# A change to a kernel

A Trainium2 kernel in raw Bass. Each change is traced through the code before it is run; then its result is given, and at the end why.

## The inputs

The reference program's inputs, by name, type and shape:

~~~text
x: float32 [2, 512, 128]
ctx_1024: float32 [2, 32, 128]
mask_BxSxS2_bf0: bool [2, 512, 32]
mask_BxS2_bf0: bool [2, 32]
mask_Bx1xSxS2_if1: int32 [2, 1, 512, 32]
L0_attn_qkv_w: float32 [384, 128]
L0_attn_qkv_b: float32 [384]
L0_attn_proj_w: float32 [128, 128]
L0_attn_proj_b: float32 [128]
L0_xattn_Wq: float32 [128, 128]
L0_xattn_bq: float32 [128]
L0_xattn_Wk: float32 [128, 128]
L0_xattn_bk: float32 [128]
L0_xattn_Wv: float32 [128, 128]
L0_xattn_bv: float32 [128]
L0_xattn_Wo: float32 [128, 128]
L0_xattn_bo: float32 [128]
L0_ffn_w1: float32 [512, 128]
L0_ffn_b1: float32 [512]
L0_ffn_w2: float32 [128, 512]
L0_ffn_b2: float32 [128]
L1_attn_Wq: float32 [128, 128]
L1_attn_Wk: float32 [128, 128]
L1_attn_Wv: float32 [128, 128]
L1_attn_Wo: float32 [128, 128]
L1_attn_bo: float32 [128]
L1_xattn_Wv: float32 [128, 128]
L1_xattn_Wk: float32 [128, 128]
L1_xattn_Wq: float32 [128, 128]
L1_xattn_Wo: float32 [128, 128]
L1_xattn_bo: float32 [128]
L1_ffn_W1: float32 [512, 128]
L1_ffn_b1: float32 [512]
L1_ffn_W2: float32 [128, 512]
L1_ffn_b2: float32 [128]
~~~

## The kernel

This version passes the check below. Parts that the changes do not touch are left out, as marked.

~~~python
from contextlib import ExitStack
import numpy as np
import concourse.bass as bass
from concourse import mybir
from concourse.alu_op_type import AluOpType as ALU
F32 = mybir.dt.float32
BF16 = mybir.dt.bfloat16
U8 = mybir.dt.uint8
I32 = mybir.dt.int32
ACT = mybir.ActivationFunctionType
AX = mybir.AxisListType
RMAX = bass.bass_isa.ReduceOp.max
RADD = bass.bass_isa.ReduceOp.add
B, S, D, H, S2, F = 2, 512, 128, 16, 32, 512
HD = D // H
P = 128
NT = B * S // P
TB = S // P
# ... lines 19 to 24 stand in the diff
_c = 0
for _n, _w in (("qkv", 384), ("proj", D), ("xq0", D), ("xk0", D), ("xv0", D), ("xo0", D), ("aq", D), ("ak", D),
# ... lines 27 to 31 left out
C_COLS = 4 + FC
R_AT = {}
_c = 0
for _n, _w in (("qkv_b", 384), ("xbv", D), ("res0", D), ("res1", D), ("res2", D), ("res3", D), ("res4", D), ("res5", D), ("g_b1", F)):
    R_AT[_n] = (_c, _c + _w)
    _c += _w
# ... lines 38 to 44 stand in the diff
K_COLS = _c
def constants():
    k = np.zeros((P, K_COLS), np.float32)
    p = np.arange(P)
    def put(name, a):
        k[:, K_AT[name][0]:K_AT[name][1]] = a.reshape(P, -1)
# ... lines 51 to 63 stand in the diff
    for j in range(4):
        v[:, j, :D] = (p[None, :] // HD == 4 * j + p[:, None] // S2)
        v[:, j, D:] = (np.arange(H)[None, :] == 4 * j + p[:, None] // S2)
# ... lines 67 to 72 stand in the diff
ITEMS = ([(1, 0, h) for h in range(H)] + [(p, b, h) for h in range(H) for p, b in ((2, 0), (1, 1))]
         + [(2, 1, h) for h in range(H)])
def build(nc, x, xT, wT, cols, rows, consts, ctxT, w1, w2, g1, g2, m0, m1, out):
    ctx = ExitStack()
    with ctx:
        def sb(name, shape, dt=F32):
            return ctx.enter_context(nc.sbuf_tensor(name, shape, dt))
        names = {}
        def sem(name):
            if name not in names:
# ... lines 83 to 88 stand in the diff
        C = sb("C", [P, C_COLS])
        R = sb("R", [P, R_COLS])
        K = sb("K", [P, K_COLS])
        XT = [sb(f"XT{i}", [P, T]) for i in range(2)]
        X = [sb(f"X{i}", [P, NT, D]) for i in range(2)]
# ... lines 94 to 96 left out
        mv = sb("mv", [P, NT, 2])
        rstd = sb("rstd", [P, NT])
        half = sb("half", [P, NT])
        varp = sb("varp", [P, NT])
        ATT = sb("ATT", [P, NT, D])
        ATTT = sb("ATTT", [P, T])
        identB = sb("identB", [P, P], BF16)
        causalB = sb("causalB", [P, P], BF16)
        causalTB = sb("causalTB", [P, P], BF16)
        repB = sb("repB", [S2, H * S2], BF16)
# ... lines 107 to 117 stand in the diff
        den = sb("den", [P, B, 2, TB * H])
        sums = sb("sums", [P, B, 2])
# ... lines 120 to 123 left out
        fa = sb("fa", [P, B, TB * H])
# ... lines 125 to 135 left out
        mpad = mwords[:, :].bitcast(U8)[:, T:T + B]
        padf = sb("padf", [S2, B])
        mraw1 = sb("mraw1", [S2, T], I32)
# ... lines 139 to 158 stand in the diff
        gsum = sb("gsum", [P, 2])
# ... lines 160 to 169 stand in the diff
        sc1 = sb("sc1", [P, FC])
        isc1 = sb("isc1", [P, FC])
# ... lines 172 to 179 left out
        def k(name):
            return K[:, K_AT[name][0]:K_AT[name][1]]
        def tile(t, n=P):
            return slice(t * n, (t + 1) * n)
        def heads(a):
            return a.unsqueeze(2).to_broadcast([P, a.shape[1], HD])
        def split(a, n):
            return a.rearrange("p (a b) -> p a b", b=n)
        block = ctx.enter_context(nc.Block())
        @block.sync
        def _(sp):
            sp.dma_start(XT[0][:, :], xT).then_inc(sem("xT_loaded"), 16)
            sp.dma_start(w("qkv"), wT[:, 0:384]).then_inc(sem("qkv_loaded"), 16)
            sp.dma_start(C[:, :], cols).then_inc(sem("cols_loaded"), 16)
            sp.dma_start(R[:, :], rows.partition_broadcast(P)).then_inc(sem("rows_loaded"), 16)
            sp.dma_start(K[:, :], consts).then_inc(sem("consts_loaded"), 16)
            sp.dma_start(X[0][:, :, :], x.rearrange("b (t p) d -> p (b t) d", p=P)).then_inc(sem("x_loaded"), 16)
            sp.dma_start(W[:, 384:W_COLS], wT[:, 384:W_COLS]).then_inc(sem("w_loaded"), 16)
            sp.dma_start(CT[:, :], ctxT).then_inc(sem("ctx_loaded"), 16)
            sp.dma_start(mwords[:, :], m0).then_inc(sem("m0_loaded"), 16)
            sp.dma_start(mraw1[:, :], m1).then_inc(sem("m1_loaded"), 16)
            for n, a in (("w1n", w1), ("w2n", w2), ("g1n", g1), ("g2n", g2)):
# ... lines 202 to 208 stand in the diff
        def _(pool):
            chain = [0]
            def step(ins):
                chain[0] += 1
                ins.then_inc(sem("pool_step"), 1)
# ... lines 214 to 220 stand in the diff
            nc.gpsimd.tensor_copy(identB[:, :], k("ident")).then_inc(sem("identB_ready"), 1)
            nc.gpsimd.tensor_copy(causalB[:, :], k("causal"))
            nc.gpsimd.tensor_copy(causalTB[:, :], k("causalT")).then_inc(sem("causal_ready"), 1)
            nc.gpsimd.tensor_copy(repB[:, :], k("rep")[0:S2, :]).then_inc(sem("rep_ready"), 1)
            pool.wait_ge(sem("rows_loaded"), 16)
            pool.wait_ge(sem("x_loaded"), 16)
            nc.gpsimd.tensor_tensor(XB[:, :, :], X[0][:, :, :], row("res0").unsqueeze(1).to_broadcast([P, NT, D]),
                                    ALU.add).then_inc(sem("xb_ready"), 1)
# ... lines 229 to 235 left out
            for b in range(B):
                sl = slice(b * S, (b + 1) * S)
                step(nc.gpsimd.tensor_scalar(mf[:, sl], mraw0[:, sl], padf[:, b:b + 1], NEG, ALU.add, ALU.mult))
            step(nc.gpsimd.tensor_copy(MB[:, 0, :], mf[:, :]))
            step(nc.gpsimd.tensor_scalar(mf[:, :], mraw1[:, :], 0.0, -1e20, ALU.is_equal, ALU.mult))
# ... lines 241 to 251 stand in the diff
            pool.wait_ge(sem("half_set"), 1)
            ln_pool(0)
# ... lines 254 to 256 left out
                nc.gpsimd.partition_all_reduce(gall[:, n:n + 1], gsum[:, n:n + 1], P, RADD).then_inc(sem("gall_ready"), 1)
            pool.wait_ge(sem("xmax_ready"), 1)
# ... lines 259 to 293 stand in the diff
                nc.scalar.activation(xk[:, n, :], ps[:, 7, n * 64:n * 64 + 64], ACT.Identity,
                                     bias=C[:, 3:4] if n == 0 else 0.0).then_inc(sem("xk_ready"), 1)
# ... lines 296 to 301 left out
            for b in range(B):
                act.wait_ge(sem("qkv_biased"), TB * (b + 1))
                sl = QKV[:, b * TB:(b + 1) * TB, 0:2 * D]
                nc.scalar.activation(sl, sl, ACT.Sigmoid).then_inc(sem("fqk_tok"), 1)
            act.wait_ge(sem("eps_set"), 1)
            for b in range(B):
                act.wait_ge(sem("con_psum"), b + 1)
                nc.scalar.activation(fa[:, b, :], ps[:, b, 0:TB * H], ACT.Sigmoid,
                                     bias=eps1[:, 0:1]).then_inc(sem("alloc_ready"), 1)
# ... lines 311 to 318 left out
            for n in range(FC * B):
                j, b = n // B, n % B
                act.wait_ge(sem("fh_psum"), n + 1)
                nc.scalar.activation(HH[:, j * T + b * S:j * T + (b + 1) * S], bank(n % 4), ACT.Relu,
# ... lines 323 to 336 stand in the diff
                    at = 3 * (n % 2)
                    nc.scalar.activation(PE_[:, done % 2, :], ps[:, at:at + 3, :].rearrange("p a b -> p (a b)")[:, 0:HEADW],
                                         ACT.Exp, scale=SCALE).then_inc(sem("aexp_ready"), 1)
# ... lines 340 to 345 left out
            nc.scalar.copy(XQT[:, :], bank(4).bitcast(BF16)).then_inc(sem("gxT_ready"), 1)
            for t in range(NT + 1):
                if t < NT:
                    act.wait_ge(sem("gh_biased"), t + 1)
                    sl = HH[:, t * F:(t + 1) * F]
                    nc.scalar.activation(sl, sl, ACT.Gelu).then_inc(sem("gh_ready"), 1)
                if t >= 1:
# ... lines 353 to 356 left out
                    nc.scalar.copy(HQT[:, u % 2, :], bank(4 + u % 2).bitcast(BF16)[:, 0:F]).then_inc(sem("ghT_ready"), 1)
        @block.vector
        def _(dve):
            chain = [0]
            def step(ins):
                chain[0] += 1
                ins.then_inc(sem("dve_step"), 1)
                dve.wait_ge(sem("dve_step"), chain[0])
            def layer_norm(l, residual):
                dst = X[(l + 1) % 2]
                for b in range(B):
                    for t in range(b * TB, (b + 1) * TB):
                        residual(t)
# ... lines 370 to 407 stand in the diff
                    step(nc.vector.tensor_reduce(wam[:, at:at + FC], split(WN[n][:, :], D), AX.X, ALU.max,
                                                 apply_absolute_value=True))
                    c = FC
# ... lines 411 to 415 left out
                for j in range(c):
                    sl = slice(j * F // c, (j + 1) * F // c)
                    step(nc.vector.tensor_scalar(wtmp[:, sl], WN[n][:, sl], winv[:, at + j:at + j + 1], ROUND, ALU.mult, ALU.add))
                nc.vector.tensor_scalar(WQ[n][:, :], wtmp[:, :], ROUND, None, ALU.subtract).then_inc(sem(n + "_quantised"), 1)
# ... lines 420 to 427 left out
            for n in range(2):
                for b in range(B):
                    dve.wait_ge(sem("xv_psum"), 2 * B)
                    src = ps[:, 6, tile(2 * n + b)]
# ... lines 432 to 439 left out
            for t in range(NT):
                dve.wait_ge(sem("qkv_psum"), t + 1)
                nc.vector.tensor_tensor(QKV[:, t, :], ps[:, 4 + t % 4, 0:3 * D], row("qkv_b"), ALU.add).then_inc(sem("qkv_biased"), 1)
            for b in range(B):
                dve.wait_ge(sem("fqk_ready"), b + 1)
                sl = slice(b * S, (b + 1) * S)
                nc.vector.tensor_scalar(QE[:, sl], QT[:, sl], 1e-6, None, ALU.add)
                nc.vector.tensor_scalar(KE[:, sl], KT[:, sl], 1e-6, None, ALU.add)
                nc.vector.tensor_scalar(wden[:, b, 0, :], k("head16"), ksum[:, b:b + 1], None, ALU.mult)
                step(nc.vector.tensor_scalar(wden[:, b, 1, :], k("head16"), qsum[:, b:b + 1], None, ALU.mult))
                nc.vector.scalar_tensor_tensor(wden[:, b, :, :], k("head16").unsqueeze(1).to_broadcast([P, 2, H]), 1e-6,
                                               wden[:, b, :, :], ALU.mult, ALU.add).then_inc(sem("wden_ready"), 1)
# ... lines 452 to 458 left out
                    step(nc.vector.tensor_tensor(wcon[:, b, a, :], ps[:, 2 + b, tile(a, H)], k("head16"), ALU.mult))
                    step(nc.vector.tensor_reduce(sums[:, b, a:a + 1], wcon[:, b, a, :], AX.X, ALU.add))
                    step(nc.vector.tensor_scalar(sums[:, b, a:a + 1], sums[:, b, a:a + 1], 1e-6, None, ALU.add))
                    last = nc.vector.tensor_scalar(wcon[:, b, a, :], k("head16"), sums[:, b, a:a + 1], None, ALU.mult)
# ... lines 463 to 475 left out
            for b in range(B):
                dve.wait_ge(sem("kv_psum"), b + 1)
                nc.vector.tensor_tensor(kvm[:, b, :], ps[:, 4 + b, 0:D], k("headblk"), ALU.mult).then_inc(sem("kvm_ready"), 1)
                step(nc.vector.reciprocal(zr[:, b, :], ps[:, 4 + b, D:D + H]))
                dve.wait_ge(sem("alloc_ready"), b + 1)
                step(nc.vector.scalar_tensor_tensor(fa[:, b, :], fa[:, b, :], float(S), den[:, b, 0, :], ALU.mult, ALU.mult))
                step(nc.vector.tensor_tensor(split(fa[:, b, :], H), split(fa[:, b, :], H),
                                             zr[:, b, :].unsqueeze(1).to_broadcast([P, TB, H]), ALU.mult))
# ... lines 484 to 490 stand in the diff
            quantise_int8("w1n", True, 0)
            quantise_int8("w2n", False, FC)
            for n, g in enumerate(("g1n", "g2n")):
# ... lines 494 to 496 left out
            for n, g in enumerate(("g1n", "g2n")):
# ... lines 498 to 501 left out
                step(nc.vector.tensor_scalar(wtmp[:, :], wtmp[:, :], -1.0, ROUND, ALU.max, ALU.add))
                step(nc.vector.tensor_scalar(WQ[g][:, :], wtmp[:, :], ROUND, None, ALU.subtract))
                nc.vector.tensor_copy(WQ[g][:, 0:2], WQ[g][:, 0:2]).then_inc(sem(g + "_quantised"), 1)
# ... lines 505 to 517 stand in the diff
            step(nc.vector.reciprocal(isc1[:, :], sc1[:, :]))
            step(nc.vector.tensor_tensor(bq1[:, :], C[:, 4:4 + FC], isc1[:, :], ALU.mult))
            step(nc.vector.tensor_scalar(bq1[:, :], bq1[:, :], ROUND, ROUND, ALU.add, ALU.subtract))
# ... lines 521 to 531 left out
            for j in range(FC):
                sl = slice(j * T, (j + 1) * T)
                step(nc.vector.tensor_scalar(HH[:, sl], HH[:, sl], fs[:, 7:8], ROUND, ALU.mult, ALU.add))
                nc.vector.tensor_scalar(HQ[:, sl], HH[:, sl], ROUND, 255.0, ALU.subtract, ALU.min).then_inc(sem("hq_ready"), 1)
# ... lines 536 to 539 left out
            step(nc.vector.tensor_scalar(brow[:, :], brow[:, :], ROUND, ROUND, ALU.add, ALU.subtract))
# ... lines 541 to 579 stand in the diff
            cross(4, 1)
            layer_norm(4, attn_residual(4, 4))
# ... lines 582 to 588 stand in the diff
            step(nc.vector.tensor_scalar(tsc[:, 0, :], tsc[:, 0, :], ws[:, 5:6], None, ALU.mult))
            for t in range(NT):
                last = nc.vector.tensor_scalar(xqf[:, tile(t)], X[1][:, t, :], tsc[:, 1, t:t + 1], ROUND, ALU.mult, ALU.add)
            step(last)
            nc.vector.tensor_scalar(XQ[:, :], xqf[:, :], ROUND, 127.0, ALU.subtract, ALU.min).then_inc(sem("gx_ready"), 1)
            for t in range(NT + 1):
                if t < NT:
                    dve.wait_ge(sem("gh_psum"), t + 1)
                    nc.vector.scalar_tensor_tensor(HH[:, t * F:(t + 1) * F], bank(t % 4), tsc[:, 0, t:t + 1], row("g_b1"),
                                                   ALU.mult, ALU.add).then_inc(sem("gh_biased"), 1)
# ... lines 599 to 616 left out
        def _(pe):
            mm = nc.tensor.matmul
            def project(dst, name, src, b):
# ... lines 620 to 669 stand in the diff
                mm(ps[:, 7, n * 64:n * 64 + 64], w(f"xk{n}"), CT[:, :], start=True, stop=True).then_inc(sem("xk_psum"), 1)
# ... lines 671 to 683 left out
            for t in range(NT):
                if t >= 4:
                    pe.wait_ge(sem("qkv_biased"), t - 3)
                mm(ps[:, 4 + t % 4, 0:3 * D], XT[0][:, tile(t)], w("qkv"), start=True, stop=True).then_inc(sem("qkv_psum"), 1)
# ... lines 688 to 710 left out
            pe.wait_ge(sem("qkv_biased"), NT)
# ... lines 712 to 734 left out
            for n, g in enumerate(("w1n", "w2n", "g1n", "g2n")):
                pe.wait_ge(sem(g + "_quantised"), 1)
                for j in range(FC):
                    last = nc.tensor.transpose(bank(n).bitcast(BF16)[:, tile(j)], WQ[g][:, tile(j)], identB[:, :])
                last.then_inc(sem("wT_psum"), 1)
            pe.wait_ge(sem("wT_ready"), 4)
            pe.wait_ge(sem("xq_ready"), 1)
            for n in range(FC * B):
                j, b = n // B, n % B
                if n >= 4:
                    pe.wait_ge(sem("fh_ready"), n - 3)
                mm(bank(n % 4), WQT["w1n"][:, tile(j)], XQT[:, b * S:(b + 1) * S], start=True, stop=True).then_inc(sem("fh_psum"), 1)
            mm(ps[:, 4, 0:D], ws[:, FC:FC + 1].to_broadcast([P, P]), k("ident"), start=True, stop=True).then_inc(sem("srow_psum"), 1)
            pe.wait_ge(sem("hq_ready"), FC)
            for b in range(B):
                for i in range(TB):
                    t = b * TB + i
# ... lines 752 to 768 stand in the diff
            count = {1: 0, 2: 0}
            freed = []
            pending = []
            def weigh(b, h, c):
                pe.wait_ge(sem("aexp_ready"), c + 1)
                for i in range(TB):
                    o = ps[:, 6 + i // 2, ((i % 2) * H + h) * (HD + 1):((i % 2) * H + h + 1) * (HD + 1)]
                    for kt in range(i + 1):
                        at = COL2[kt] + (i - kt) * P
                        last = mm(o, PE_[:, c % 2, at:at + P], VA[:, b * TB + kt, h, :], start=(kt == 0), stop=(kt == i))
                last.then_inc(sem("pv_done"), 1)
            for n, (pas, b, h) in enumerate(ITEMS):
                if pas == 2 and h == 0:
# ... lines 782 to 812 stand in the diff
                freed.append(("max_ready" if pas == 1 else "aexp_ready", count[pas]))
# ... lines 814 to 828 left out
            for t in range(NT + 2):
                if t < NT:
                    if t >= 4:
                        pe.wait_ge(sem("gh_biased"), t - 3)
                    mm(bank(t % 4), XQT[:, tile(t)], WQT["g1n"][:, :], start=True, stop=True).then_inc(sem("gh_psum"), 1)
# ... lines 834 to 846 left out
                        last = mm(bank(6 + u // TB)[:, tile(u % TB)], HQT[:, u % 2, tile(j)], WQT["g2n"][:, tile(j)],
                                  start=(j == 0), stop=(j == FC - 1))
# ... lines 849 to 883 left out
~~~

## The check

Each version is built for the chip and then run in the instruction-level simulator with its race detector on. The run must end, and the outputs must be finite and agree with the reference within bounds. A version can fail by a data race, a semaphore race, a deadlock, NaN or inf, wrong values, a read of memory that it has not written, or a refusal by the build. The simulator fills memory that was never written with NaN and refuses most reads of bytes that still belong to an earlier tile. The race detector takes semaphore waits and drains, with what follows from them, as order. Queue order serves between TensorE's matmuls and transposes, except in the row-tile case below; on another engine it does not order a compute instruction's write after an earlier compute instruction's read, whatever the distance. It also counts as data races, when nothing orders them, two engines on one PSUM bank and 32-partition quadrant, reads included; two matmuls from different row tiles of one tiling mode into one bank and quadrant; and two Pool instructions in which different Q7 cores both read or both write the same 16 partitions, the cores being counted from each operand's start partition. A wait on an engine's compute instruction covers its earlier compute instructions. Most reads of SBUF or PSUM bytes last written under another tensor's name are refused, padding included.

## Change 1, to the kernel above

~~~diff
--- before.py
+++ after.py
@@ -19,6 +19,7 @@
 T = B * S
 FC = F // P
 SCALE = 1.0 / float(np.sqrt(HD))
+ATTN = {0: 0, 1: 1, 3: 2, 4: 3}
 ROUND = 1.5 * 2.0 ** 23
 NEG = -1e30
 W_AT = {}
@@ -38,7 +39,7 @@
 R_COLS = _c
 K_AT = {}
 _c = 0
-for _n, _w in (("ident", P), ("headblk", P), ("head16", H), ("group", 4), ("causal", P), ("causalT", P), ("sel", 4 * P),
+for _n, _w in (("ident", P), ("headblk", P), ("head16", H), ("pairmask", 2), ("causal", P), ("causalT", P),
                ("blkK", H * S2), ("blkV", 4 * (D + H)), ("rep", H * S2)):
     K_AT[_n] = (_c, _c + _w)
     _c += _w
@@ -51,13 +52,10 @@
     put("ident", np.eye(P))
     put("headblk", (p[:, None] // HD == p[None, :] // HD))
     put("head16", (p[:, None] // HD == np.arange(H)[None, :]))
-    put("group", (p[:, None] // HD % 4 == np.arange(4)[None, :]))
+    put("pairmask", (p[:, None] // HD % 2 == np.arange(2)[None, :])
+        & ((p[:, None] < 16 * PRODUCTS) | ((p[:, None] // 16 == PRODUCTS) & (p[:, None] % HD < 3))))
     put("causal", np.where(p[None, :] > p[:, None], NEG, 0.0))
     put("causalT", np.where(p[:, None] > p[None, :], NEG, 0.0))
-    sel = np.zeros((P, 4, P))
-    for g in range(4):
-        sel[g::32, g, :] = 1.0
-    put("sel", sel)
     hk = np.arange(H * S2)
     put("blkK", (p[:, None] // HD == hk[None, :] // S2))
     v = np.zeros((P, 4, D + H))
@@ -67,6 +65,11 @@
     put("blkV", v)
     put("rep", np.where(p[:, None] < S2, p[:, None] == hk[None, :] % S2, 0.0))
     return k
+PRODUCTS = 6
+STACKS = ((0, 3, 0, 0), (3, 2, 0, 1), (5, 1, 0, 2))
+PAIRS = H // 2
+ROWS1 = 16 * PRODUCTS
+ROWS2 = ROWS1 + 16
 COL1 = {3: 0, 2: 512, 0: 896, 1: 1024}
 COL2 = {0: 0, 1: 512, 3: 896, 2: 1024}
 HEADW = 1280
@@ -83,6 +86,7 @@
                 names[name] = ctx.enter_context(nc.semaphore(name))
             return names[name]
         ps = ctx.enter_context(nc.psum_tensor("ps", [P, 8, 512], F32))
+        bounce = nc.dram_tensor("bounce", (2, B, P, 3, S), BF16, kind="Internal").ap()
         def bank(n):
             return ps[:, n, :]
         W = sb("W", [P, W_COLS])
@@ -107,11 +111,25 @@
         eps1 = sb("eps1", [P, 1])
         HH = sb("HH", [P, FC * T])
         QKV = HH[:, 0:NT * 3 * D].rearrange("p (t c) -> p t c", t=NT)
-        KG = HH[:, :].rearrange("p (g n) -> p g n", g=4)
+        KS = HH[:, :].bitcast(BF16).rearrange("p (h n) -> p h n", h=PAIRS)
+        scratch = sb("scratch", [P, 3 * T])
+        KT, QE, KE = (scratch[:, i * T:(i + 1) * T] for i in range(3))
+        SS = scratch[:, 0:T].rearrange("p (a h k) -> p a h k", a=2, h=H)
+        PP = scratch[:, T:2 * T].rearrange("p (a n) -> p a n", a=2)
+        PT = scratch[:, 2 * T:3 * T].rearrange("p (a n) -> p a n", a=2)
+        parts = scratch[:, :].bitcast(BF16).rearrange("p (a c n) -> p a c n", a=2, c=3)
+        QC, KC = parts[:, 0], parts[:, 1]
+        KUall = [sb(f"KU{u}", [P, PAIRS * T], BF16) for u in range(2)]
+        KU = [a[:, :].rearrange("p (h n) -> p h n", h=PAIRS) for a in KUall]
+        HQ = KUall[0][:, 0:FC * T]
+        XQ = KUall[0][:, 4 * T:5 * T]
+        XQT = sb("XQT", [P, T], BF16)[:, :]
+        xqf = KUall[0][:, 6 * T:8 * T].bitcast(F32)
+        WNAMES = ("w1n", "w2n", "g1n", "g2n")
+        WN = {n: KUall[1][:, 2 * F * i:2 * F * (i + 1)].bitcast(F32) for i, n in enumerate(WNAMES)}
+        WQ = {n: KUall[1][:, F * (8 + i):F * (9 + i)] for i, n in enumerate(WNAMES)}
+        wtmp = KUall[1][:, 12 * F:14 * F].bitcast(F32)
         QT = sb("QT", [P, T])
-        KT = sb("KT", [P, T])
-        QE = sb("QE", [P, T])
-        KE = sb("KE", [P, T])
         qsum = sb("qsum", [P, B])
         ksum = sb("ksum", [P, B])
         wden = sb("wden", [P, B, 2, H])
@@ -139,20 +157,17 @@
         mf = sb("mf", [S2, T])
         MB = sb("MB", [S2, 2, T], BF16)
         xmax = sb("xmax", [P, NT, H])
-        SS = sb("SS", [P, 2, H, S2])
-        PP = sb("PP", [P, 2, H * S2])
-        PT = sb("PT", [P, 2, H * S2])
         xz = sb("xz", [P, 2, H])
         xv = sb("xv", [P, 2, H])
         VA = sb("VA", [P, NT, H, HD + 1])
-        negm = sb("negm", [P, NT, P])
-        negmT = sb("negmT", [P, T])
+        rest = sb("rest", [P, 2, S])
+        QS = sb("QS", [P, PAIRS, T], BF16)
+        negm = sb("negm", [P, NT, H])
+        nrest = sb("nrest", [P, 2, TB * H])
+        NS = sb("NS", [P, NT, H, HD], BF16)
         PE_ = sb("PE_", [P, 2, HEADW])
         rz = sb("rz", [P, TB * H])
-        WN = {n: sb(n, [P, F]) for n in ("w1n", "w2n", "g1n", "g2n")}
-        WQ = {n: sb(n + "q", [P, F], BF16) for n in WN}
         WQT = {n: sb(n + "t", [P, F], BF16) for n in WN}
-        wtmp = sb("wtmp", [P, F])
         wam = sb("wam", [P, 8])
         ws = sb("ws", [P, 8])
         winv = sb("winv", [P, 8])
@@ -160,10 +175,6 @@
         gall = sb("gall", [P, 2])
         fs = sb("fs", [P, 16])
         fall = sb("fall", [P, 2])
-        xqf = sb("xqf", [P, T])
-        XQ = sb("XQ", [P, T], BF16)
-        XQT = sb("XQT", [P, T], BF16)
-        HQ = sb("HQ", [P, FC * T], BF16)
         HQT = sb("HQT", [P, 2, F], BF16)
         hmax = sb("hmax", [P, 8])
         bq1 = sb("bq1", [P, FC])
@@ -202,7 +213,21 @@
                 src = a.rearrange("(j p) d -> p j d", p=P) if a.shape[0] == F else a
                 dst = split(WN[n][:, :], D) if a.shape[0] == F else WN[n][:, :]
                 sp.dma_start(dst, src).then_inc(sem(n + "_loaded"), 16)
-            sp.wait_ge(sem("ln5_applied"), NT)
+            sp.wait_ge(sem("ks_ones"), 1)
+            for b in range(B):
+                sl = slice(b * S, (b + 1) * S)
+                for n, (name, src, dst) in enumerate((("q", QC, QS), ("k", KC, KS))):
+                    sp.wait_ge(sem(f"{name}_split"), b + 1)
+                    sp.dma_start(bounce[n, b, :, :, :], src[:, :, sl]).then_inc(sem(f"{name}_out{b}"), 16)
+                for n, (name, src, dst) in enumerate((("q", QC, QS), ("k", KC, KS))):
+                    sp.wait_ge(sem(f"{name}_out{b}"), 16)
+                    stored = bounce[n, b, :, :, :].rearrange("(h r) c n -> c r h n", r=16)
+                    for at, count, part_q, part_k in STACKS:
+                        for i in range(count):
+                            part = part_q + i if n == 0 else part_k
+                            sp.dma_start(dst[16 * (at + i):16 * (at + i) + 16, :, sl], stored[part, :, :, :]
+                                         ).then_inc(sem(f"{name}_stacked{b}"), 16)
+            sp.wait_ge(sem("ln_applied"), NT * 5 + NT)
             sp.dma_start(out.rearrange("b (t p) d -> p (b t) d", p=P), X[0][:, :, :]).then_inc(sem("stored"), 16)
             sp.wait_ge(sem("stored"), 16)
         @block.gpsimd
@@ -214,7 +239,7 @@
                 pool.wait_ge(sem("pool_step"), chain[0])
             nc.gpsimd.memset(half[:, :], -0.5).then_inc(sem("half_set"), 1)
             nc.gpsimd.memset(ones[:, :], 1.0).then_inc(sem("ones_set"), 1)
-            nc.gpsimd.memset(negm[:, :, :], 0.0).then_inc(sem("negm_cleared"), 1)
+            nc.gpsimd.memset(NS[:, :, :, :], 0.0).then_inc(sem("ns_cleared"), 1)
             nc.gpsimd.memset(eps1[:, :], 1e-6).then_inc(sem("eps_set"), 1)
             nc.gpsimd.memset(VA[:, :, :, HD:HD + 1], 1.0).then_inc(sem("va_ones"), 1)
             pool.wait_ge(sem("consts_loaded"), 16)
@@ -241,11 +266,11 @@
             nc.gpsimd.tensor_copy(MB[:, 1, :], mf[:, :]).then_inc(sem("masks_ready"), 1)
             def ln_pool(l):
                 for b in range(B):
-                    pool.wait_ge(sem(f"ln{l}_var"), b + 1)
+                    pool.wait_ge(sem("ln_var"), B * l + b + 1)
                     sl = slice(b * TB, (b + 1) * TB)
-                    nc.gpsimd.tensor_tensor(rstd[:, sl], varp[:, sl], half[:, sl], ALU.pow).then_inc(sem(f"ln{l}_rstd"), 1)
+                    nc.gpsimd.tensor_tensor(rstd[:, sl], varp[:, sl], half[:, sl], ALU.pow).then_inc(sem("ln_rstd"), 1)
                 if l in (0, 2, 3, 4):
-                    pool.wait_ge(sem(f"ln{l}_applied"), NT)
+                    pool.wait_ge(sem("ln_applied"), NT * l + NT)
                     nc.gpsimd.tensor_tensor(XB[:, :, :], X[(l + 1) % 2][:, :, :],
                                             row(f"res{l + 1}").unsqueeze(1).to_broadcast([P, NT, D]),
                                             ALU.add).then_inc(sem("xb_ready"), 1)
@@ -259,35 +284,37 @@
             nc.gpsimd.partition_all_reduce(fall[:, 0:1], fs[:, 0:1], P, RMAX).then_inc(sem("xall_ready"), 1)
             pool.wait_ge(sem("hmax_ready"), 1)
             nc.gpsimd.partition_all_reduce(fall[:, 1:2], fs[:, 1:2], P, RMAX).then_inc(sem("hall_ready"), 1)
+            pool.wait_ge(sem("hq_ready"), FC)
+            nc.gpsimd.memset(KS[96:P, :, :], 1.0).then_inc(sem("ks_ones"), 1)
             for l in range(2, 6):
                 ln_pool(l)
         @block.scalar
         def _(act):
             def xt_copy(l):
                 for b in range(B):
-                    act.wait_ge(sem(f"xT{l}_psum"), b + 1)
-                    nc.scalar.copy(XT[l % 2][:, b * S:(b + 1) * S], bank(4 + b)).then_inc(sem(f"xT{l}_ready"), 1)
+                    act.wait_ge(sem("xT_psum"), B * (l - 1) + b + 1)
+                    nc.scalar.copy(XT[l % 2][:, b * S:(b + 1) * S], bank(4 + b)).then_inc(sem("xT_ready"), 1)
             def att_copy(l):
                 for b in range(B):
-                    act.wait_ge(sem(f"attT{l}_psum"), b + 1)
-                    nc.scalar.copy(ATTT[:, b * S:(b + 1) * S], bank(4 + b)).then_inc(sem(f"attT{l}_ready"), 1)
+                    act.wait_ge(sem("attT_psum"), B * ATTN[l] + b + 1)
+                    nc.scalar.copy(ATTT[:, b * S:(b + 1) * S], bank(4 + b)).then_inc(sem("attT_ready"), 1)
             def cross(l, n):
                 if n == 0:
                     pass
                 for b in range(B):
-                    act.wait_ge(sem(f"xq{n}_psum"), b + 1)
+                    act.wait_ge(sem("xq_psum"), B * n + b + 1)
                     nc.scalar.activation(QT[:, b * S:(b + 1) * S], bank(b), ACT.Identity,
-                                         bias=C[:, 2:3] if n == 0 else 0.0).then_inc(sem(f"xq{n}_ready"), 1)
+                                         bias=C[:, 2:3] if n == 0 else 0.0).then_inc(sem("xq_ready"), 1)
                 for t in range(NT):
-                    act.wait_ge(sem(f"xs{n}_shifted"), t + 1)
+                    act.wait_ge(sem("xs_shifted"), NT * n + t + 1)
                     if t >= 2:
-                        act.wait_ge(sem(f"xp{n}_transposed"), t - 1)
+                        act.wait_ge(sem("xp_transposed"), NT * n + t - 1)
                     nc.scalar.activation(PP[:, t % 2, :], SS[:, t % 2, :, :].rearrange("p h k -> p (h k)"), ACT.Exp,
-                                         scale=SCALE).then_inc(sem(f"xp{n}_ready"), 1)
-                    act.wait_ge(sem(f"xp{n}_transposed"), t + 1)
+                                         scale=SCALE).then_inc(sem("xp_ready"), 1)
+                    act.wait_ge(sem("xp_transposed"), NT * n + t + 1)
                     if t >= 2:
-                        act.wait_ge(sem(f"xo{n}_psum"), t - 1)
-                    nc.scalar.copy(PT[:, t % 2, :], bank(2 + t % 2)).then_inc(sem(f"xpT{n}_ready"), 1)
+                        act.wait_ge(sem("xo_psum"), NT * n + t - 1)
+                    nc.scalar.copy(PT[:, t % 2, :], bank(2 + t % 2)).then_inc(sem("xpT_ready"), 1)
             act.wait_ge(sem("cols_loaded"), 16)
             for n in range(2):
                 act.wait_ge(sem("xk_psum"), 2)
@@ -323,14 +350,22 @@
                                      bias=bq1[:, j:j + 1], scale=sc1[:, j:j + 1]).then_inc(sem("fh_ready"), 1)
             xt_copy(3)
             for b in range(B):
-                act.wait_ge(sem("aq_psum"), b + 1)
-                nc.scalar.copy(QT[:, b * S:(b + 1) * S], bank(b)).then_inc(sem("aq_ready"), 1)
+                sl = slice(b * S, (b + 1) * S)
+                for n, (name, C3) in enumerate((("q", QC), ("k", KC))):
+                    act.wait_ge(sem(f"a{name}_psum"), b + 1)
+                    nc.scalar.copy(C3[:, 0, sl], bank(2 * n + b)).then_inc(sem(f"{name}_high"), 1)
+                for n, (name, C3) in enumerate((("q", QC), ("k", KC))):
+                    act.wait_ge(sem(f"{name}_rest"), b + 1)
+                    nc.scalar.copy(C3[:, 1, sl], rest[:, n, :]).then_inc(sem(f"{name}_middle"), 1)
             done = 0
             for n, (pas, b, h) in enumerate(ITEMS):
                 if pas == 2:
                     if h == 0:
-                        act.wait_ge(sem("negm_psum"), b + 1)
-                        nc.scalar.copy(negmT[:, b * S:(b + 1) * S], bank(6)).then_inc(sem("negmT_ready"), 1)
+                        for t in range(b * TB, (b + 1) * TB):
+                            act.wait_ge(sem("negm_psum"), t + 1)
+                            nc.scalar.copy(QS[ROWS1:ROWS2, :, tile(t)],
+                                           split(bank(6 + t % 2).bitcast(BF16), P)[ROWS1:ROWS2, :, :]
+                                           ).then_inc(sem("negmT_ready"), 1)
                     act.wait_ge(sem("sT_psum"), done + 1)
                     if done >= 2:
                         act.wait_ge(sem("pv_done"), done - 1)
@@ -370,38 +405,38 @@
                         step(nc.vector.bn_stats(stats[:, t, :], RES[:, t, :]))
                         step(nc.vector.bn_aggr(mv[:, t, :], stats[:, t, :]))
                     sl = slice(b * TB, (b + 1) * TB)
-                    nc.vector.tensor_scalar(varp[:, sl], mv[:, sl, 1], 1e-5, None, ALU.add).then_inc(sem(f"ln{l}_var"), 1)
-                for b in range(B):
-                    dve.wait_ge(sem(f"ln{l}_rstd"), b + 1)
+                    nc.vector.tensor_scalar(varp[:, sl], mv[:, sl, 1], 1e-5, None, ALU.add).then_inc(sem("ln_var"), 1)
+                for b in range(B):
+                    dve.wait_ge(sem("ln_rstd"), B * l + b + 1)
                     for t in range(b * TB, (b + 1) * TB):
                         nc.vector.tensor_scalar(dst[:, t, :], RES[:, t, :], mv[:, t, 0:1], rstd[:, t:t + 1],
-                                                ALU.subtract, ALU.mult).then_inc(sem(f"ln{l}_applied"), 1)
+                                                ALU.subtract, ALU.mult).then_inc(sem("ln_applied"), 1)
             def attn_residual(l, xb):
                 def residual(t):
-                    dve.wait_ge(sem(f"y{l}_psum"), t // TB + 1)
+                    dve.wait_ge(sem("y_psum"), B * l + t // TB + 1)
                     dve.wait_ge(sem("xb_ready"), xb)
                     step(nc.vector.tensor_tensor(RES[:, t, :], ps[:, 6 + t // TB, tile(t % TB)], XB[:, t, :], ALU.add))
                 return residual
             def cross(l, n):
                 for t in range(NT + 1):
                     if t < NT:
-                        dve.wait_ge(sem(f"xs{n}_psum"), t + 1)
+                        dve.wait_ge(sem("xs_psum"), NT * n + t + 1)
                         s3 = split(bank(t % 2), S2)
                         step(nc.vector.tensor_reduce(xmax[:, t, :], s3, AX.X, ALU.max))
                         if t >= 2:
-                            dve.wait_ge(sem(f"xp{n}_ready"), t - 1)
+                            dve.wait_ge(sem("xp_ready"), NT * n + t - 1)
                         nc.vector.tensor_tensor(SS[:, t % 2, :, :], s3, xmax[:, t, :].unsqueeze(2).to_broadcast([P, H, S2]),
-                                                ALU.subtract).then_inc(sem(f"xs{n}_shifted"), 1)
+                                                ALU.subtract).then_inc(sem("xs_shifted"), 1)
                     if t >= 1:
                         u = t - 1
-                        dve.wait_ge(sem(f"xo{n}_psum"), u + 1)
+                        dve.wait_ge(sem("xo_psum"), NT * n + u + 1)
                         o = bank(6 + u % 2)
                         step(nc.vector.reciprocal(xz[:, u % 2, :], o[:, D:D + H]))
                         if n == 0:
                             step(nc.vector.tensor_scalar(xv[:, u % 2, :], xmax[:, u, :], NEG / 2, None, ALU.is_gt))
                             step(nc.vector.tensor_tensor(xz[:, u % 2, :], xz[:, u % 2, :], xv[:, u % 2, :], ALU.mult))
                         nc.vector.tensor_tensor(split(ATT[:, u, :], HD), split(o[:, 0:D], HD), heads(xz[:, u % 2, :]),
-                                                ALU.mult).then_inc(sem(f"att{l}_ready"), 1)
+                                                ALU.mult).then_inc(sem("att_ready"), 1)
             def quantise_int8(n, by_chunk, at):
                 dve.wait_ge(sem(n + "_loaded"), 16)
                 if by_chunk:
@@ -484,7 +519,7 @@
             for b in range(B):
                 dve.wait_ge(sem("fo_psum"), b + 1)
                 nc.vector.tensor_tensor(ATT[:, b * TB:(b + 1) * TB, :].rearrange("p t (h d) -> p (t h) d", d=HD),
-                                        split(bank(b), HD), heads(fa[:, b, :]), ALU.mult).then_inc(sem("att0_ready"), TB)
+                                        split(bank(b), HD), heads(fa[:, b, :]), ALU.mult).then_inc(sem("att_ready"), TB)
             layer_norm(0, attn_residual(0, 1))
             cross(1, 0)
             layer_norm(1, attn_residual(1, 2))
@@ -505,13 +540,13 @@
             for n, g in enumerate(("w1n", "w2n", "g1n", "g2n")):
                 dve.wait_ge(sem("wT_psum"), n + 1)
                 nc.vector.tensor_copy(WQT[g][:, :], bank(n).bitcast(BF16)[:, 0:F]).then_inc(sem("wT_ready"), 1)
-            dve.wait_ge(sem("ln1_applied"), NT)
+            dve.wait_ge(sem("ln_applied"), NT * 1 + NT)
             step(nc.vector.tensor_reduce(fs[:, 0:1], X[0][:, :, :], AX.XY, ALU.max))
             nc.vector.tensor_copy(fs[:, 2:3], fs[:, 0:1]).then_inc(sem("xmax_ready"), 1)
             dve.wait_ge(sem("xall_ready"), 1)
             step(nc.vector.tensor_scalar(fs[:, 4:5], fall[:, 0:1], 1e-8, 1.0 / 255.0, ALU.max, ALU.mult))
             step(nc.vector.reciprocal(fs[:, 5:6], fs[:, 4:5]))
-            dve.wait_ge(sem("xT2_ready"), 2)
+            dve.wait_ge(sem("xT_ready"), B * 1 + 2)
             step(nc.vector.tensor_scalar(xqf[:, :], XT[0][:, :], fs[:, 5:6], 0.0, ALU.mult, ALU.max))
             nc.vector.tensor_scalar(XQT[:, :], xqf[:, :], ROUND, ROUND, ALU.add, ALU.subtract).then_inc(sem("xq_ready"), 1)
             step(nc.vector.tensor_scalar(sc1[:, :], ws[:, 0:FC], fs[:, 4:5], None, ALU.mult))
@@ -541,39 +576,64 @@
             step(nc.vector.tensor_tensor(brow[:, :], brow[:, :], srow[:, :], ALU.mult))
             step(nc.vector.tensor_tensor(XB[:, :, :], X[0][:, :, :], brow[:, :].unsqueeze(1).to_broadcast([P, NT, D]), ALU.add))
             def ffn_residual(t):
-                dve.wait_ge(sem("y2_psum"), t // TB + 1)
+                dve.wait_ge(sem("y_psum"), B * 2 + t // TB + 1)
                 step(nc.vector.tensor_tensor(RES[:, t, :], ps[:, 6 + t // TB, tile(t % TB)], srow[:, :], ALU.mult))
                 step(nc.vector.tensor_tensor(RES[:, t, :], RES[:, t, :], XB[:, t, :], ALU.add))
             layer_norm(2, ffn_residual)
             for b in range(B):
-                dve.wait_ge(sem("ak_psum"), b + 1)
-                for g in range(4):
-                    last = nc.vector.tensor_scalar(KG[:, g, b * S:(b + 1) * S], bank(2 + b), k("group")[:, g:g + 1], None, ALU.mult)
-                last.then_inc(sem("kg_ready"), 1)
+                sl = slice(b * S, (b + 1) * S)
+                for n, (name, C3) in enumerate((("q", QC), ("k", KC))):
+                    dve.wait_ge(sem(f"{name}_high"), b + 1)
+                    if b:
+                        dve.wait_ge(sem(f"{name}_split"), b)
+                    nc.vector.tensor_tensor(rest[:, n, :], bank(2 * n + b), C3[:, 0, sl], ALU.subtract
+                                            ).then_inc(sem(f"{name}_rest"), 1)
+                for n, (name, C3) in enumerate((("q", QC), ("k", KC))):
+                    dve.wait_ge(sem(f"{name}_middle"), b + 1)
+                    dve.wait_ge(sem(f"{name}_rest"), b + 1)
+                    nc.vector.tensor_tensor(C3[:, 2, sl], rest[:, n, :], C3[:, 1, sl], ALU.subtract
+                                            ).then_inc(sem(f"{name}_split"), 1)
             for b in range(B):
                 dve.wait_ge(sem("av_psum"), b + 1)
                 nc.vector.tensor_copy(VA[:, b * TB:(b + 1) * TB, :, 0:HD].rearrange("p t h d -> p (t h) d"),
                                       split(bank(6 + b), HD)).then_inc(sem("va_ready"), 1)
-            dve.wait_ge(sem("negm_cleared"), 1)
+            for b in range(B):
+                sl = slice(b * S, (b + 1) * S)
+                dve.wait_ge(sem(f"k_stacked{b}"), 16 * PRODUCTS)
+                if b == 0:
+                    dve.wait_ge(sem("ks_ones"), 1)
+                for u in range(2):
+                    nc.vector.tensor_scalar(KU[u][:, :, sl], KS[:, :, sl], k("pairmask")[:, u:u + 1], None, ALU.mult
+                                            ).then_inc(sem("ku_ready"), 1)
+            dve.wait_ge(sem("ns_cleared"), 1)
             done = 0
+            def split_maxima(b):
+                dve.wait_ge(sem("max_ready"), H * (b + 1))
+                m = negm[:, b * TB:(b + 1) * TB, :].rearrange("p t h -> p (t h)")
+                parts = [NS[:, b * TB:(b + 1) * TB, :, c].rearrange("p t h -> p (t h)") for c in range(3)]
+                step(nc.vector.tensor_copy(parts[0], m))
+                step(nc.vector.tensor_tensor(nrest[:, 0, :], m, parts[0], ALU.subtract))
+                step(nc.vector.tensor_copy(parts[1], nrest[:, 0, :]))
+                nc.vector.tensor_tensor(parts[2], nrest[:, 0, :], parts[1], ALU.subtract).then_inc(sem("ns_ready"), 1)
             def pv_out(b):
                 dve.wait_ge(sem("pv_done"), H * (b + 1))
                 for i in range(TB):
                     o = ps[:, 6 + i // 2, (i % 2) * H * (HD + 1):(i % 2 + 1) * H * (HD + 1)].rearrange("p (h e) -> p h e", e=HD + 1)
                     step(nc.vector.reciprocal(rz[:, tile(i, H)], o[:, :, HD]))
                     nc.vector.tensor_tensor(split(ATT[:, b * TB + i, :], HD), o[:, :, 0:HD], heads(rz[:, tile(i, H)]),
-                                            ALU.mult).then_inc(sem("att3_ready"), 1)
+                                            ALU.mult).then_inc(sem("att_ready"), 1)
             for n, (pas, b, h) in enumerate(ITEMS):
                 if pas == 1:
                     dve.wait_ge(sem("s_psum"), done + 1)
                     at = 3 * (n % 2)
                     flat = ps[:, at:at + 3, :].rearrange("p a b -> p (a b)")
-                    c = 32 * (h // 4) + h % 4
                     for i in range(TB):
-                        last = nc.vector.tensor_reduce(negm[:, b * TB + i, c:c + 1], flat[:, COL1[i]:COL1[i] + P * (i + 1)],
+                        last = nc.vector.tensor_reduce(negm[:, b * TB + i, h:h + 1], flat[:, COL1[i]:COL1[i] + P * (i + 1)],
                                                        AX.X, ALU.max, negate=True)
                     last.then_inc(sem("max_ready"), 1)
                     done += 1
+                    if h == H - 1:
+                        split_maxima(b)
             pv_out(0)
             pv_out(1)
             layer_norm(3, attn_residual(3, 3))
@@ -582,7 +642,7 @@
             def token_scales(amax, a, ws_at):
                 n = amax.shape[1]
                 return n
-            dve.wait_ge(sem("ln4_applied"), NT)
+            dve.wait_ge(sem("ln_applied"), NT * 4 + NT)
             step(nc.vector.tensor_reduce(tsc[:, 0, :], X[1][:, :, :], AX.X, ALU.max, apply_absolute_value=True))
             step(nc.vector.tensor_scalar(tsc[:, 0, :], tsc[:, 0, :], 1e-5, 1.0 / 127.0, ALU.max, ALU.mult))
             step(nc.vector.reciprocal(tsc[:, 1, :], tsc[:, 0, :]))
@@ -620,50 +680,50 @@
                 return mm(dst, w(name), src[:, b * S:(b + 1) * S], start=True, stop=True)
             def attention_tail(l, name):
                 for b in range(B):
-                    pe.wait_ge(sem(f"att{l}_ready"), TB * (b + 1))
+                    pe.wait_ge(sem("att_ready"), NT * ATTN[l] + TB * (b + 1))
                     for i in range(TB):
                         last = nc.tensor.transpose(bank(4 + b)[:, tile(i)], ATT[:, b * TB + i, :], k("ident"))
-                    last.then_inc(sem(f"attT{l}_psum"), 1)
-                for b in range(B):
-                    pe.wait_ge(sem(f"attT{l}_ready"), b + 1)
+                    last.then_inc(sem("attT_psum"), 1)
+                for b in range(B):
+                    pe.wait_ge(sem("attT_ready"), B * ATTN[l] + b + 1)
                     for i in range(TB):
                         last = mm(bank(6 + b)[:, tile(i)], ATTT[:, tile(b * TB + i)], w(name), start=True, stop=True)
-                    last.then_inc(sem(f"y{l}_psum"), 1)
+                    last.then_inc(sem("y_psum"), 1)
             def transpose_x(l):
                 for b in range(B):
-                    pe.wait_ge(sem(f"ln{l - 1}_applied"), TB * (b + 1))
+                    pe.wait_ge(sem("ln_applied"), NT * (l - 1) + TB * (b + 1))
                     for i in range(TB):
                         last = nc.tensor.transpose(bank(4 + b)[:, tile(i)], X[l % 2][:, b * TB + i, :], k("ident"))
-                    last.then_inc(sem(f"xT{l}_psum"), 1)
+                    last.then_inc(sem("xT_psum"), 1)
             def cross(l, n):
                 for b in range(B):
-                    pe.wait_ge(sem(f"xT{l}_ready"), b + 1)
-                    project(bank(b), f"xq{n}", XT[l % 2], b).then_inc(sem(f"xq{n}_psum"), 1)
-                pe.wait_ge(sem(f"xq{n}_ready"), B)
+                    pe.wait_ge(sem("xT_ready"), B * (l - 1) + b + 1)
+                    project(bank(b), f"xq{n}", XT[l % 2], b).then_inc(sem("xq_psum"), 1)
+                pe.wait_ge(sem("xq_ready"), B * n + B)
                 for t in range(NT + 2):
                     if t < NT:
                         if t >= 2:
-                            pe.wait_ge(sem(f"xs{n}_shifted"), t - 1)
+                            pe.wait_ge(sem("xs_shifted"), NT * n + t - 1)
                         mm(bank(t % 2), QT[:, tile(t)], KB[:, n, t // TB, :, :].rearrange("p h k -> p (h k)"),
                            start=True, stop=False)
-                        mm(bank(t % 2), MB[:, n, tile(t)], repB[:, :], start=False, stop=True).then_inc(sem(f"xs{n}_psum"), 1)
+                        mm(bank(t % 2), MB[:, n, tile(t)], repB[:, :], start=False, stop=True).then_inc(sem("xs_psum"), 1)
                     if 1 <= t <= NT:
                         u = t - 1
-                        pe.wait_ge(sem(f"xp{n}_ready"), u + 1)
+                        pe.wait_ge(sem("xp_ready"), NT * n + u + 1)
                         if u >= 2:
-                            pe.wait_ge(sem(f"xpT{n}_ready"), u - 1)
+                            pe.wait_ge(sem("xpT_ready"), NT * n + u - 1)
                         for j in range(4):
                             last = nc.tensor.transpose(bank(2 + u % 2)[:, tile(j)], PP[:, u % 2, tile(j)], k("ident"))
-                        last.then_inc(sem(f"xp{n}_transposed"), 1)
+                        last.then_inc(sem("xp_transposed"), 1)
                     if t >= 2:
                         u = t - 2
-                        pe.wait_ge(sem(f"xpT{n}_ready"), u + 1)
+                        pe.wait_ge(sem("xpT_ready"), NT * n + u + 1)
                         if u >= 2:
-                            pe.wait_ge(sem(f"att{l}_ready"), u - 1)
+                            pe.wait_ge(sem("att_ready"), NT * ATTN[l] + u - 1)
                         for j in range(4):
                             last = mm(bank(6 + u % 2)[:, 0:D + H], PT[:, u % 2, tile(j)], VB[:, n, u // TB, j, :],
                                       start=(j == 0), stop=(j == 3))
-                        last.then_inc(sem(f"xo{n}_psum"), 1)
+                        last.then_inc(sem("xo_psum"), 1)
             pe.wait_ge(sem("w_loaded"), 16)
             pe.wait_ge(sem("ctx_loaded"), 16)
             for n in range(2):
@@ -752,17 +812,17 @@
                     for j in range(FC):
                         last = mm(bank(6 + b)[:, tile(i)], HQ[:, j * T + t * P:j * T + (t + 1) * P], WQT["w2n"][:, tile(j)],
                                   start=(j == 0), stop=(j == FC - 1))
-                last.then_inc(sem("y2_psum"), 1)
+                last.then_inc(sem("y_psum"), 1)
             transpose_x(3)
             for b in range(B):
-                pe.wait_ge(sem("xT3_ready"), b + 1)
+                pe.wait_ge(sem("xT_ready"), B * 2 + b + 1)
                 project(bank(b), "aq", XT[1], b).then_inc(sem("aq_psum"), 1)
                 project(bank(2 + b), "ak", XT[1], b).then_inc(sem("ak_psum"), 1)
                 for i in range(TB):
                     last = mm(bank(6 + b)[:, tile(i)], XT[1][:, tile(b * TB + i)], w("av"), start=True, stop=True)
                 last.then_inc(sem("av_psum"), 1)
-            pe.wait_ge(sem("aq_ready"), B)
-            pe.wait_ge(sem("kg_ready"), B)
+            pe.wait_ge(sem("q_rest"), B)
+            pe.wait_ge(sem("k_rest"), B)
             pe.wait_ge(sem("va_ready"), B)
             pe.wait_ge(sem("va_ones"), 1)
             pe.wait_ge(sem("causal_ready"), 1)
@@ -782,31 +842,36 @@
                     if b == 1:
                         while pending:
                             weigh(*pending.pop(0))
-                    pe.wait_ge(sem("max_ready"), H * (b + 1))
+                    pe.wait_ge(sem("ns_ready"), b + 1)
                     if b == 1:
-                        pe.wait_ge(sem("att3_ready"), TB)
-                    for i in range(TB):
-                        last = nc.tensor.transpose(bank(6)[:, tile(i)], negm[:, b * TB + i, :], k("ident"))
-                    last.then_inc(sem("negm_psum"), 1)
-                    pe.wait_ge(sem("negmT_ready"), b + 1)
+                        pe.wait_ge(sem("att_ready"), NT * 2 + TB)
+                    for t in range(b * TB, (b + 1) * TB):
+                        if t >= b * TB + 2:
+                            pe.wait_ge(sem("negmT_ready"), t - 1)
+                        for r in range(PAIRS):
+                            last = nc.tensor.transpose(split(bank(6 + t % 2).bitcast(BF16), P)[ROWS1:ROWS2, r, :],
+                                                       NS[:, t, 2 * r:2 * r + 2, :].rearrange("p u c -> p (u c)"), identB[:, :])
+                        last.then_inc(sem("negm_psum"), 1)
+                    pe.wait_ge(sem("negmT_ready"), TB * (b + 1))
+                if pas == 1 and h == 0:
+                    pe.wait_ge(sem(f"q_stacked{b}"), 16 * PRODUCTS)
+                    pe.wait_ge(sem("ku_ready"), 2 * (b + 1))
                 if n >= 2:
                     pe.wait_ge(sem(freed[n - 2][0]), freed[n - 2][1])
-                g, j = h % 4, h // 4
-                rows4 = slice(32 * j, 32 * j + 32)
+                r, u = h // 2, h % 2
                 at = 3 * (n % 2)
                 flat = ps[:, at:at + 3, :].rearrange("p a b -> p (a b)")
                 t0 = b * TB
                 for i in ((3, 2, 0, 1) if pas == 1 else (0, 1, 3, 2)):
                     if pas == 1:
                         o = flat[:, COL1[i]:COL1[i] + P * (i + 1)]
-                        mm(o, QT[rows4, tile(t0 + i)], KG[rows4, g, t0 * P:(t0 + i + 1) * P], start=True, stop=True)
+                        mm(o, QS[0:ROWS1, r, tile(t0 + i)], KU[u][0:ROWS1, r, t0 * P:(t0 + i + 1) * P], start=True, stop=True)
                         last = mm(o[:, i * P:(i + 1) * P], identB[:, :], causalB[:, :], start=False, stop=True,
                                   skip_group_check=True)
                     else:
                         o = flat[:, COL2[i]:COL2[i] + P * (TB - i)]
                         q = slice((t0 + i) * P, (t0 + TB) * P)
-                        mm(o, KG[rows4, g, tile(t0 + i)], QT[rows4, q], start=True, stop=False)
-                        mm(o, k("sel")[rows4, tile(g)], negmT[rows4, q], start=False, stop=True)
+                        mm(o, KU[u][0:ROWS2, r, tile(t0 + i)], QS[0:ROWS2, r, q], start=True, stop=True)
                         last = mm(o[:, 0:P], identB[:, :], causalTB[:, :], start=False, stop=True, skip_group_check=True)
                 last.then_inc(sem("s_psum" if pas == 1 else "sT_psum"), 1)
                 count[pas] += 1
~~~

### Trace

1. The diff, hunk by hunk.
- Constants: `ATTN`; `group` and `sel` leave, `pairmask` enters; `PRODUCTS`, `STACKS`, `PAIRS`, `ROWS1`=96, `ROWS2`=112.
- Buffers: DRAM `bounce`; `KS` over HH; `scratch` shared by KT/QE/KE, SS/PP/PT and QC/KC; `KUall` shared by HQ, XQ, xqf, WN, WQ, wtmp; new `rest`, `QS`, `nrest`, `NS`.
- SP queue: split parts go out to `bounce` and return stacked.
- Pool: NS and KS memsets; layer-norm semaphores lose their layer number.
- ACT: `xT`, `attT`, `xq`, `xs`, `xp`, `xo`, `xpT` lose their numbers; new high and middle copies; max rows copied into QS.
- DVE: the same renames; split, KU masking, `split_maxima`.
- PE: the same renames; 16-row transposes at partitions 96 to 111; score matmuls over 96 or 112 rows.

2. Do the merged layer-norm counters hold? `ln_applied` gains 8 per layer from DVE alone. Layer 0 ends at 8, layer 2 at 24, layer 5 at 48. The waits are `NT * l + NT`, and `NT * (l - 1) + TB * (b + 1)` in `transpose_x`: 4 and 8 for l=1, 20 and 24 for l=3. `ln_var` and `ln_rstd` reach 2l+2 and are waited at `B * l + b + 1`. These agree.

3. `att_ready` gets 4+4 from the linear attention, then 8 per attention, so bases 0, 8, 16, 24 match `ATTN` times NT. The pass-2 wait `NT * 2 + TB` is 20, met by `pv_out(0)`. `y_psum` gets 2 per layer in the order 0, 1, 2, 3, 4, with the FFN's line as layer 2. `xT_psum` and `xT_ready` run over l=1 to 4 with base 2(l-1): 3 and 4 for the FFN, 5 and 6 for l=3. Each has one incrementing engine, so the counts stand.

4. The stacking. `STACKS` yields 3+2+1=6 DMAs, each adding 16, so `q_stacked0` reaches 96 = `16 * PRODUCTS`, the value awaited. Each read of `bounce` follows a wait of 16 on its own `q_out{b}` or `k_out{b}`. The Trainium skill says the full count means all data has landed, so the read-back is ordered. Source `[part]` has shape [16, 8, 512] and the destination slice has the same shape. SP reads QC and KC only after `q_split`/`k_split`.

5. KS rows 96 to 127 are set to 1.0 after `hq_ready` reaches FC=4, the last DVE read of HH; rows 0 to 95 come by DMA after `ks_ones`. `KU` reads all 128 rows after both waits. `pairmask` keeps rows 0 to 95 by half and rows 96 to 98 and 104 to 106 in the seventh block, which agrees with the `(u c)` transposes. QS rows 96 to 111 are written by the ACT copy before PE passes `negmT_ready` at 4 or 8. The transpose output starts at partition 96, a legal column tile.

6. PSUM banks in the split: ACT reads bank 0, then bank 2; DVE reads bank 0 only after `q_high`. With b=1 the banks are 1 and 3. Pass 1 writes banks 0 to 5 after `q_rest` and `k_rest` reach 2. No bank clash appears there.

7. The overlays. KUall[1] ends at 14F=7168 of 8192 columns; KUall[0] ends at 8T=8192. The WN, WQ and wtmp regions are disjoint. KU is written after the FFN quantities are consumed, behind layer_norm(2). Nothing found.

8. The cross-attention names. `xs_shifted`, `xp_ready`, `xp_transposed`, `xpT_ready` and `xo_psum` add 8 per n and are waited with base `NT * n`. Another name is `xq_ready`. ACT in `cross` now does `.then_inc(sem("xq_ready"), 1)` twice per n, where it was `xq0_ready` and `xq1_ready`. Is that name used elsewhere? DVE has `nc.vector.tensor_scalar(XQT[:, :], xqf[:, :], ROUND, ROUND, ALU.add, ALU.subtract).then_inc(sem("xq_ready"), 1)`, and PE has `pe.wait_ge(sem("xq_ready"), 1)` ahead of the FFN matmuls. `sem(name)` returns the same semaphore for an equal name, so one semaphore now serves two purposes.

9. Run it. Cross n=0: ACT brings the value to 2 and PE's wait `B * n + B` = 2 passes. At the FFN, PE waits `wT_ready` 4, then `xq_ready` 1, which has been met since the cross. PE then issues `mm(bank(n % 4), WQT["w1n"]..., XQT[:, b * S:(b + 1) * S], ...)`. Does another wait cover the XQT write? `wT_ready` is incremented by DVE's four WQT copies, which precede the XQT write in DVE's program. After them DVE still has the wait on `ln_applied`, the reduction, the Pool all-reduce through `xall_ready`, the wait on `xT_ready` 4, xqf, and only then XQT. The first four matmuls (n=0 to 3) have no `fh_ready` wait. Nothing orders DVE's write of XQT before PE's read.

10. The second use. DVE makes the value 3; in cross n=1 the awaited 4 is met by ACT's first QT half, so PE may read the second half of QT while ACT writes it. For t=0 to 3 the matmul uses the first half only; t=4 reads the second half, with later waits on `xs_shifted` and other work that may in practice lead there.

11. What appears first? On the likely timing PE reads XQT before it holds anything, so NaN could also arise, but XQT is a plain tensor with no earlier tile. The read and the write are unordered on every schedule. A semaphore race is less apt: the ACT increments of cross n=0 precede the DVE one through the cross-attention's own dependencies, so the order of these increments is fixed, and it is the data that is left bare.

12. Forecast: the split, stacking and overlays check out, but the rename merges `xq_ready` with the FFN's semaphore of that name. The first failure expected is a data race on XQT between PE's FFN matmul and DVE's write; NaN or an unwritten read ranks second.

Verdict before the run: it fails with a data race (chance of passing: 3 in 100).

### Result

The version read memory that it had not written, or went out of bounds.

~~~text
RuntimeError: Attempt to read data for sbuf tensor XQT (id: 32) accessed memory that's uninitialized
~~~

## Trying a fix

Step 8 found the shared name `xq_ready`, and step 9 the open wait. The message names `XQT`: PE's wait for 1 is already met by ACT's 2 from cross n=0, so the FFN matmul reads `XQT` before DVE writes it. Cross needs its own semaphore; that also cures step 10.

~~~diff
--- before.py
+++ after.py
@@ -305,5 +305,5 @@
                     act.wait_ge(sem("xq_psum"), B * n + b + 1)
                     nc.scalar.activation(QT[:, b * S:(b + 1) * S], bank(b), ACT.Identity,
-                                         bias=C[:, 2:3] if n == 0 else 0.0).then_inc(sem("xq_ready"), 1)
+                                         bias=C[:, 2:3] if n == 0 else 0.0).then_inc(sem("xq_copied"), 1)
                 for t in range(NT):
                     act.wait_ge(sem("xs_shifted"), NT * n + t + 1)
@@ -700,5 +700,5 @@
                     pe.wait_ge(sem("xT_ready"), B * (l - 1) + b + 1)
                     project(bank(b), f"xq{n}", XT[l % 2], b).then_inc(sem("xq_psum"), 1)
-                pe.wait_ge(sem("xq_ready"), B * n + B)
+                pe.wait_ge(sem("xq_copied"), B * n + B)
                 for t in range(NT + 2):
                     if t < NT:
~~~

`xq_ready` is again raised only by DVE, after XQT is written, so PE's wait for 1 covers that write. `xq_copied` is raised only by ACT, reaching 2 and 4, which are the values PE awaits. The patch adds one semaphore. The chief risk is a hidden fault in the later splitting, DRAM round trip or overlays, which the failing run had not reached; the printed waits there appear to hold. A pass is likely. Chance of passing: 82 in 100.

The patched version failed with a data race.

~~~text
RaceCondition: Serialization hazard (Pool instruction with Q7 core 0 writing SBUF partitions 96-111 then Pool instruction with Q7 core 6 writing SBUF partitions 96-111): the earlier instruction is Pool instruction #34 and engine Pool is only synchronized with Pool instructions through #33 when the current instruction issues; two Q7 cores both reading, or both writing, the same 16 SBUF partitions at the same time can corrupt data and hang the Pool engine (seen on trn2 hardware). Make the Pool engine wait for the earlier instruction's completion before it issues the current one.
Earlier instruction:
I-157 :  PL Memset wait:S[hq_ready]>=4 out=[dt.bfloat16@HH_set+786432:[[8192, 32], [1, 8192]]] mode=Const constant=16256  update:S[ks_ones]++1
Current instruction:
[cut]
~~~

### A second try, on top of the first

The first fault is gone: the run no longer stops at XQT, and one that it hid shows. The earlier instruction is change 1's `nc.gpsimd.memset(KS[96:P, :, :], 1.0)`, Pool instruction #34, which raises `ks_ones`. Its operand starts at partition 96, so core 0 writes 96-111. The current instruction is cut. By the printed order it is the `rstd` tensor_tensor of `ln_pool(2)`: it starts at partition 0, so core 6 writes 96-111. Between them Pool waits only on `ln_var`, which DVE can raise from the FFN without `ks_ones`, so Pool is synchronized only through #33. Pool must wait for `ks_ones` before `ln_pool(2)`. The other printed Pool operands start at partition 0, so the slip shows nowhere else; steps 1 and 5 passed over this memset's cores.

~~~diff
--- before.py
+++ after.py
@@ -287,4 +287,5 @@
             pool.wait_ge(sem("hq_ready"), FC)
             nc.gpsimd.memset(KS[96:P, :, :], 1.0).then_inc(sem("ks_ones"), 1)
+            pool.wait_ge(sem("ks_ones"), 1)
             for l in range(2, 6):
                 ln_pool(l)
~~~

The memset alone raises `ks_ones`, once, and the new wait covers its completion before any later Pool instruction. It depends on nothing behind it, so it cannot deadlock, and the waits of SP and DVE for 1 still hold. No semaphore or buffer is added. The remaining risk is another hidden fault in the stacking or in pass 2, which this run may not have reached; their printed waits recount correctly, so a pass is more likely than not. Chance of passing: 82 in 100.

The patched version passed the check.

The pass confirms both repairs together: `xq_copied` separates the two counters, and the wait on `ks_ones` orders the memset before later Pool work. Neither was tested alone as a passing version, and the patched version was not run on a chip. It gives up only the overlap of the memset with the next Pool instruction. Renaming the FFN's pair in DVE and PE would serve too. "That also cures step 10" is loose: step 10's read of QT was already covered by `xp_ready` at 9. What the early 4 left open was PE's write of bank 1. The first try's remark that the later printed waits "appear to hold" missed that no wait covers the KS memset before the next Pool instruction.

## Why change 1 failed

A semaphore wait proves one producer's progress only while no other increment can supply the count, and `sem(name)` returns one semaphore per name. The rule decides the first fault. Before the change, `xq0_ready` and `xq1_ready` kept ACT's increments apart from `xq_ready`, so PE's wait for 1 depended on DVE's write. `wT_ready` at 4 counts DVE copies that precede that write. That PE's first FFN matmul is the reader is likely; the message names no instruction.

The second fault has its own rule. The Trainium skill's GPSIMD page states that consecutive Pool instructions are no barrier between Q7 cores, and the check counts the cores from each operand's start partition. Before the change, no memset of KS stood ahead of `ln_pool(2)`.

On a chip the first fault would do harm (not run): the engines run in parallel and synchronise only through semaphores, the Trainium skill's architecture overview says, so the matmul could consume stale data.

The trace in hindsight. Steps 8 and 9 found the first cause. Step 11 chose the wrong symptom, and step 12 and the verdict kept it. It took "unordered on every schedule" to mean that the race is reported first, and set the unwritten read aside because "XQT is a plain tensor with no earlier tile". The check also fails a read of memory that the version has not written, and step 9 had already listed the DVE work left after `wT_ready`.

Step 10's suspicion about QT was left open, yet it closes. Before t=4, PE at t=1 waits `xp_ready` at `NT * n + u + 1` = 9. ACT raises that only after both QT copies in its program, and a wait on an engine's compute instruction covers its earlier compute instructions. Step 10 missed another effect of the early 4: at t=1 PE's matmul writes `bank(t % 2)`, bank 1, before that `xp_ready` wait, while ACT's second QT copy may still be reading bank 1. In the patched version the two copies alone bring `xq_copied` to 4 there.

Step 12's claim that "the split, stacking and overlays check out" was too broad, as the second run showed. Step 5 checked the KS memset against DVE and the DMAs, but not against the next Pool instruction, whose operand starts at another partition. The wait on `ln_var` there comes from DVE and does not cover the memset.

To carry over. When numbered semaphores are merged under one name, search for that name already in use. If a wait is then met early, check whether the tensor it guarded has any earlier write, since an unwritten read may be reported before a race. For a new Pool instruction that starts at another partition, compare its cores with those of its Pool neighbours.
